# Buffering of the latent-attention key tile in a four-layer attention and FFN kernel scheduled by interleaved generators

A Trainium2 kernel in Tile, reviewed for correctness before it was run.

## The reference

~~~python
import numpy as np
import jax
import jax.numpy as jnp
def _softmax(x, axis=-1):
    return jax.nn.softmax(x, axis=axis)
def _gelu(x):
    return jax.nn.gelu(x, approximate=True)
def _silu(x):
    return jax.nn.silu(x)
def _sigmoid(x):
    return jax.nn.sigmoid(x)
def _layernorm(x, axis=-1, eps=1e-05):
    m = jnp.mean(x, axis=axis, keepdims=True)
    v = jnp.var(x, axis=axis, keepdims=True)
    return (x - m) / jnp.sqrt(v + eps)
def _scatter_add(tgt, idx, src, axis=0):
    return tgt.at[idx].add(src)
def _segment_sum(src, seg, n):
    return jax.ops.segment_sum(src, seg, n)
kernel_name = 'mk_sandwich_d2_jaxref_r8_be8f3e'
def setup_inputs(seed: int=0):
    np.random.seed(seed)
    _w = jnp.asarray
    def _L0_attn_setup():
        import jax, jax.numpy as jnp
        import numpy as np
        B, T, D, H = (1, 512, 128, 16)
        DK = D // H
        SCALE = 1.0 / float(np.sqrt(DK))
        NEG = -1000000000.0
        key = jax.random.key(seed)
        k1, k2, k3 = jax.random.split(key, 3)
        x = jax.random.normal(k1, (B, T, D), dtype=jnp.float32)
        Wqkv = jax.random.normal(k2, (3 * D, D), dtype=jnp.float32) * 0.02
        Wout = jax.random.normal(k3, (D, D), dtype=jnp.float32) * 0.02
        return {'x': x, 'Wqkv': Wqkv, 'Wout': Wout}
    _L0_attn_in = _L0_attn_setup()
    def _L0_ffn_setup():
        import jax, jax.numpy as jnp
        import numpy as np
        B, T, C = (2, 256, 128)
        H, D = (16, 64)
        CR = 8
        R = C // CR
        ROPE = D // 2
        NOPE = D - ROPE
        E, K, I, S = (8, 2, 64, 1)
        THETA = 100000.0
        EPS = 1e-05
        def _rmsnorm(x, w):
            rms = jnp.sqrt(jnp.mean(x * x, axis=-1, keepdims=True) + EPS)
            return w * (x / rms)
        def _rope(xh):
            d = xh.shape[-1]
            t = jnp.arange(xh.shape[2], dtype=jnp.float32)
            freqs = 1.0 / THETA ** (jnp.arange(0, d, 2, dtype=jnp.float32) / d)
            ang = jnp.outer(t, freqs)
            cos, sin = (jnp.cos(ang), jnp.sin(ang))
            xr = xh.reshape(xh.shape[:-1] + (d // 2, 2))
            x0, x1 = (xr[..., 0], xr[..., 1])
            rot = jnp.stack([x0 * cos - x1 * sin, x0 * sin + x1 * cos], axis=-1)
            return rot.reshape(xh.shape)
        def _attention(x, Wq, Wkva, Wkvb, Wo):
            b, t, _ = x.shape
            q = (x @ Wq).reshape(b, t, H, D).transpose(0, 2, 1, 3)
            ckv = x @ Wkva
            kv_latent, k_rope = (ckv[:, :, :R], ckv[:, :, R:])
            kv = (kv_latent @ Wkvb).reshape(b, t, H, NOPE).transpose(0, 2, 1, 3)
            k_rope = jnp.broadcast_to(k_rope[:, None, :, :], (b, H, t, ROPE))
            q_nope, q_rope = (q[..., :NOPE], q[..., NOPE:])
            q = jnp.concatenate([q_nope, _rope(q_rope)], axis=-1)
            k = jnp.concatenate([kv, _rope(k_rope)], axis=-1)
            v = jnp.concatenate([kv, jnp.zeros_like(k_rope)], axis=-1)
            att = jnp.einsum('bhqd,bhkd->bhqk', q, k) / jnp.sqrt(jnp.float32(D))
            mask = jnp.tril(jnp.ones((t, t), dtype=bool))
            att = jnp.where(mask, att, jnp.float32(-jnp.inf))
            att = jax.nn.softmax(att, axis=-1)
            y = jnp.einsum('bhqk,bhkd->bhqd', att, v)
            y = y.transpose(0, 2, 1, 3).reshape(b, t, H * D)
            return y @ Wo
        def _experts(x_flat, Wg, Wu, Wd):
            g = jax.nn.silu(jnp.einsum('nc,eci->nei', x_flat, Wg))
            u = jnp.einsum('nc,eci->nei', x_flat, Wu)
            return jnp.einsum('nei,eic->nec', g * u, Wd)
        def _moe(x, Wgate, expert_bias, Wg, Wu, Wd, sWg, sWu, sWd):
            b, t, c = x.shape
            xf = x.reshape(-1, c)
            shared = jnp.mean(_experts(xf, sWg, sWu, sWd), axis=1)
            logits = xf @ Wgate + expert_bias
            probs = jax.nn.softmax(logits, axis=-1)
            topk_p, topk_i = jax.lax.top_k(probs, K)
            topk_p = topk_p / jnp.sum(topk_p, axis=-1, keepdims=True)
            comb = jnp.sum(jax.nn.one_hot(topk_i, E, dtype=xf.dtype) * topk_p[..., None], axis=1)
            routed = jnp.einsum('ne,nec->nc', comb, _experts(xf, Wg, Wu, Wd))
            return (shared + routed).reshape(b, t, c)
        key = jax.random.key(seed)
        ks = jax.random.split(key, 16)
        w = lambda k, shp: jax.random.normal(k, shp, dtype=jnp.float32) * 0.02
        return {'x': jax.random.normal(ks[0], (B, T, C), dtype=jnp.float32), 'w_ln1': jnp.ones((C,), jnp.float32), 'Wq': w(ks[1], (C, H * D)), 'Wkva': w(ks[2], (C, R + ROPE)), 'Wkvb': w(ks[3], (R, H * NOPE)), 'Wo': w(ks[4], (H * D, C)), 'w_ln2': jnp.ones((C,), jnp.float32), 'Wgate': w(ks[5], (C, E)), 'expert_bias': jnp.zeros((E,), jnp.float32), 'Wg': w(ks[6], (E, C, I)), 'Wu': w(ks[7], (E, C, I)), 'Wd': w(ks[8], (E, I, C)), 'sWg': w(ks[9], (S, C, I)), 'sWu': w(ks[10], (S, C, I)), 'sWd': w(ks[11], (S, I, C))}
    _L0_ffn_in = _L0_ffn_setup()
    def _L1_attn_setup():
        import jax, jax.numpy as jnp
        import numpy as np
        N_HEAD = 16
        key = jax.random.key(seed)
        k1, k2 = jax.random.split(key)
        B, T, C = (4, 256, 128)
        x = jax.random.normal(k1, (B, T, C), dtype=jnp.float32)
        w_qkv = jax.random.normal(k2, (C, 3 * C), dtype=jnp.float32) * (1.0 / np.sqrt(C))
        return {'x': x, 'w_qkv': w_qkv}
    _L1_attn_in = _L1_attn_setup()
    def _L1_ffn_setup():
        import jax, jax.numpy as jnp
        import numpy as np
        D_MODEL, D_FF, RANK = (128, 512, 32)
        B, S = (4, 512)
        key = jax.random.key(seed)
        ks = jax.random.split(key, 7)
        return {'x': jax.random.normal(ks[0], (B, S, D_MODEL), dtype=jnp.float32), 'U1': jax.random.normal(ks[1], (D_MODEL, RANK), dtype=jnp.float32) * 0.02, 'V1': jax.random.normal(ks[2], (RANK, D_FF), dtype=jnp.float32) * 0.02, 'b1': jnp.zeros((D_FF,), dtype=jnp.float32), 'U2': jax.random.normal(ks[3], (D_FF, RANK), dtype=jnp.float32) * 0.02, 'V2': jax.random.normal(ks[4], (RANK, D_MODEL), dtype=jnp.float32) * 0.02, 'b2': jnp.zeros((D_MODEL,), dtype=jnp.float32)}
    _L1_ffn_in = _L1_ffn_setup()
    _d = {'L0_attn_x': _L0_attn_in['x'], 'L0_attn_Wqkv': _L0_attn_in['Wqkv'], 'L0_attn_Wout': _L0_attn_in['Wout'], 'L0_ffn_w_ln1': _L0_ffn_in['w_ln1'], 'L0_ffn_Wq': _L0_ffn_in['Wq'], 'L0_ffn_Wkva': _L0_ffn_in['Wkva'], 'L0_ffn_Wkvb': _L0_ffn_in['Wkvb'], 'L0_ffn_Wo': _L0_ffn_in['Wo'], 'L0_ffn_w_ln2': _L0_ffn_in['w_ln2'], 'L0_ffn_Wgate': _L0_ffn_in['Wgate'], 'L0_ffn_expert_bias': _L0_ffn_in['expert_bias'], 'L0_ffn_Wg': _L0_ffn_in['Wg'], 'L0_ffn_Wu': _L0_ffn_in['Wu'], 'L0_ffn_Wd': _L0_ffn_in['Wd'], 'L0_ffn_sWg': _L0_ffn_in['sWg'], 'L0_ffn_sWu': _L0_ffn_in['sWu'], 'L0_ffn_sWd': _L0_ffn_in['sWd'], 'L1_attn_w_qkv': _L1_attn_in['w_qkv'], 'L1_ffn_U1': _L1_ffn_in['U1'], 'L1_ffn_V1': _L1_ffn_in['V1'], 'L1_ffn_b1': _L1_ffn_in['b1'], 'L1_ffn_U2': _L1_ffn_in['U2'], 'L1_ffn_V2': _L1_ffn_in['V2'], 'L1_ffn_b2': _L1_ffn_in['b2']}
    _x0 = _d['L0_attn_x']
    _d['L0_attn_x'] = jax.random.normal(jax.random.fold_in(jax.random.key(seed), 1), (4, 1024, 128), dtype=_x0.dtype)
    del _x0
    return _d
def reference(L0_attn_x, L0_attn_Wqkv, L0_attn_Wout, L0_ffn_w_ln1, L0_ffn_Wq, L0_ffn_Wkva, L0_ffn_Wkvb, L0_ffn_Wo, L0_ffn_w_ln2, L0_ffn_Wgate, L0_ffn_expert_bias, L0_ffn_Wg, L0_ffn_Wu, L0_ffn_Wd, L0_ffn_sWg, L0_ffn_sWu, L0_ffn_sWd, L1_attn_w_qkv, L1_ffn_U1, L1_ffn_V1, L1_ffn_b1, L1_ffn_U2, L1_ffn_V2, L1_ffn_b2):
    def _L0_attn_ref(x, Wqkv, Wout):
        import jax, jax.numpy as jnp
        import numpy as np
        B, T, D, H = (1, 512, 128, 16)
        DK = D // H
        SCALE = 1.0 / float(np.sqrt(DK))
        NEG = -1000000000.0
        b, t, d = x.shape
        qkv = jnp.einsum('btd,ed->bte', x, Wqkv)
        qkv = qkv.reshape(b, t, 3, H, DK).transpose(2, 0, 3, 1, 4)
        q, k, v = (qkv[0], qkv[1], qkv[2])
        scores = jnp.einsum('bhtd,bhsd->bhts', q, k) * SCALE
        scores = jnp.clip(scores, -10.0, 10.0)
        mask = jnp.triu(jnp.full((t, t), NEG, dtype=scores.dtype), k=1)
        scores = scores + mask[None, None, :, :]
        attn = jax.nn.softmax(scores, axis=-1)
        out = jnp.einsum('bhts,bhsd->bhtd', attn, v)
        out = out.transpose(0, 2, 1, 3).reshape(b, t, d)
        return jnp.einsum('btd,ed->bte', out, Wout)
    def _L0_ffn_ref(x, w_ln1, Wq, Wkva, Wkvb, Wo, w_ln2, Wgate, expert_bias, Wg, Wu, Wd, sWg, sWu, sWd):
        import jax, jax.numpy as jnp
        import numpy as np
        B, T, C = (2, 256, 128)
        H, D = (16, 64)
        CR = 8
        R = C // CR
        ROPE = D // 2
        NOPE = D - ROPE
        E, K, I, S = (8, 2, 64, 1)
        THETA = 100000.0
        EPS = 1e-05
        def _rmsnorm(x, w):
            rms = jnp.sqrt(jnp.mean(x * x, axis=-1, keepdims=True) + EPS)
            return w * (x / rms)
        def _rope(xh):
            d = xh.shape[-1]
            t = jnp.arange(xh.shape[2], dtype=jnp.float32)
            freqs = 1.0 / THETA ** (jnp.arange(0, d, 2, dtype=jnp.float32) / d)
            ang = jnp.outer(t, freqs)
            cos, sin = (jnp.cos(ang), jnp.sin(ang))
            xr = xh.reshape(xh.shape[:-1] + (d // 2, 2))
            x0, x1 = (xr[..., 0], xr[..., 1])
            rot = jnp.stack([x0 * cos - x1 * sin, x0 * sin + x1 * cos], axis=-1)
            return rot.reshape(xh.shape)
        def _attention(x, Wq, Wkva, Wkvb, Wo):
            b, t, _ = x.shape
            q = (x @ Wq).reshape(b, t, H, D).transpose(0, 2, 1, 3)
            ckv = x @ Wkva
            kv_latent, k_rope = (ckv[:, :, :R], ckv[:, :, R:])
            kv = (kv_latent @ Wkvb).reshape(b, t, H, NOPE).transpose(0, 2, 1, 3)
            k_rope = jnp.broadcast_to(k_rope[:, None, :, :], (b, H, t, ROPE))
            q_nope, q_rope = (q[..., :NOPE], q[..., NOPE:])
            q = jnp.concatenate([q_nope, _rope(q_rope)], axis=-1)
            k = jnp.concatenate([kv, _rope(k_rope)], axis=-1)
            v = jnp.concatenate([kv, jnp.zeros_like(k_rope)], axis=-1)
            att = jnp.einsum('bhqd,bhkd->bhqk', q, k) / jnp.sqrt(jnp.float32(D))
            mask = jnp.tril(jnp.ones((t, t), dtype=bool))
            att = jnp.where(mask, att, jnp.float32(-jnp.inf))
            att = jax.nn.softmax(att, axis=-1)
            y = jnp.einsum('bhqk,bhkd->bhqd', att, v)
            y = y.transpose(0, 2, 1, 3).reshape(b, t, H * D)
            return y @ Wo
        def _experts(x_flat, Wg, Wu, Wd):
            g = jax.nn.silu(jnp.einsum('nc,eci->nei', x_flat, Wg))
            u = jnp.einsum('nc,eci->nei', x_flat, Wu)
            return jnp.einsum('nei,eic->nec', g * u, Wd)
        def _moe(x, Wgate, expert_bias, Wg, Wu, Wd, sWg, sWu, sWd):
            b, t, c = x.shape
            xf = x.reshape(-1, c)
            shared = jnp.mean(_experts(xf, sWg, sWu, sWd), axis=1)
            logits = xf @ Wgate + expert_bias
            probs = jax.nn.softmax(logits, axis=-1)
            topk_p, topk_i = jax.lax.top_k(probs, K)
            topk_p = topk_p / jnp.sum(topk_p, axis=-1, keepdims=True)
            comb = jnp.sum(jax.nn.one_hot(topk_i, E, dtype=xf.dtype) * topk_p[..., None], axis=1)
            routed = jnp.einsum('ne,nec->nc', comb, _experts(xf, Wg, Wu, Wd))
            return (shared + routed).reshape(b, t, c)
        x = x + _attention(_rmsnorm(x, w_ln1), Wq, Wkva, Wkvb, Wo)
        residual = x
        xn = _rmsnorm(x, w_ln2)
        x_out = _moe(xn, Wgate, expert_bias, Wg, Wu, Wd, sWg, sWu, sWd)
        return residual + x_out
    def _L1_attn_ref(x, w_qkv):
        import jax, jax.numpy as jnp
        import numpy as np
        N_HEAD = 16
        B, T, C = x.shape
        H = N_HEAD
        D = C // H
        qkv = x @ w_qkv
        q, k, v = jnp.split(qkv, 3, axis=2)
        q = q.reshape(B, T, H, D).transpose(0, 2, 1, 3)
        k = k.reshape(B, T, H, D).transpose(0, 2, 1, 3)
        v = v.reshape(B, T, H, D).transpose(0, 2, 1, 3)
        scale = np.float32(1.0 / np.sqrt(D))
        att = jnp.einsum('bhqd,bhkd->bhqk', q, k) * scale
        causal = jnp.tril(jnp.ones((T, T), dtype=bool))
        att = jnp.where(causal, att, -jnp.inf)
        att = jax.nn.softmax(att, axis=-1)
        out = jnp.einsum('bhqk,bhkd->bhqd', att, v)
        return out.transpose(0, 2, 1, 3).reshape(B, T, C)
    def _L1_ffn_ref(x, U1, V1, b1, U2, V2, b2):
        import jax, jax.numpy as jnp
        import numpy as np
        D_MODEL, D_FF, RANK = (128, 512, 32)
        B, S = (4, 512)
        P = jnp.einsum('bsd,dr->bsr', x, U1)
        H = jax.nn.gelu(jnp.einsum('bsr,rf->bsf', P, V1) + b1)
        Q = jnp.einsum('bsf,fr->bsr', H, U2)
        return jnp.einsum('bsr,rd->bsd', Q, V2) + b2
    x = L0_attn_x
    x = x + _layernorm(_L0_attn_ref(_layernorm(x, axis=-1), L0_attn_Wqkv, L0_attn_Wout), axis=-1)
    x = x + _layernorm(_L0_ffn_ref(_layernorm(x, axis=-1), L0_ffn_w_ln1, L0_ffn_Wq, L0_ffn_Wkva, L0_ffn_Wkvb, L0_ffn_Wo, L0_ffn_w_ln2, L0_ffn_Wgate, L0_ffn_expert_bias, L0_ffn_Wg, L0_ffn_Wu, L0_ffn_Wd, L0_ffn_sWg, L0_ffn_sWu, L0_ffn_sWd), axis=-1)
    x = x + _layernorm(_L1_attn_ref(_layernorm(x, axis=-1), L1_attn_w_qkv), axis=-1)
    x = x + _layernorm(_L1_ffn_ref(_layernorm(x, axis=-1), L1_ffn_U1, L1_ffn_V1, L1_ffn_b1, L1_ffn_U2, L1_ffn_V2, L1_ffn_b2), axis=-1)
    return x
_drawn_inputs = setup_inputs
def setup_inputs(seed=0):
    import zlib
    import numpy as np
    out = dict(_drawn_inputs(seed))
    spreads = {'L0_ffn_w_ln1': (1.0, 0.6),
     'L0_ffn_w_ln2': (1.0, 0.6),
     'L0_ffn_expert_bias': (0.0, 0.8),
     'L1_ffn_b1': (0.0, 0.8),
     'L1_ffn_b2': (0.0, 0.331)}
    factors = {'L0_ffn_Wq': 8.0,
     'L0_ffn_Wkva': 8.0,
     'L0_ffn_Wkvb': 8.0,
     'L0_ffn_Wo': 8.0,
     'L0_ffn_Wgate': 8.0,
     'L0_ffn_Wg': 8.0,
     'L0_ffn_Wu': 8.0,
     'L0_ffn_Wd': 8.0,
     'L0_ffn_sWg': 8.0,
     'L0_ffn_sWu': 8.0,
     'L0_ffn_sWd': 8.0,
     'L1_ffn_U1': 8.0,
     'L1_ffn_V1': 8.0,
     'L1_ffn_U2': 5.726,
     'L1_ffn_V2': 6.014}
    for name, (base, spread) in spreads.items():
        noise = np.random.default_rng([zlib.crc32(name.encode()), seed]).standard_normal(out[name].shape)
        drawn = base * np.exp(spread * noise) if base else spread * noise
        out[name] = jnp.asarray(drawn.astype(out[name].dtype))
    for name, factor in factors.items():
        out[name] = (out[name] * factor).astype(out[name].dtype)
    return out
~~~

## The kernel before

This version deadlocked:

~~~text
DeadlockException: Deadlock detected!
Tile v2l_8337 (needed by I-8338, InstMemset from kernel.py::409) is waiting for a slot of tag 'v2' of pool 'pool2' (bufs=2); all of that tag's slots are held by v2l_4657, v2l_6372.
Tile qT4_17594 (needed by I-17595, InstMemset from kernel.py::687) is waiting for a slot of tag 'qT4' (without tag= or offset=, a tile's tag is its name) of pool 'pool2' (bufs=2); all of that tag's slots are held by qT4_15897, qT4_15953.
Tile v_13260 (needed by I-13261, InstMemset from kernel.py::248) is waiting for a slot of tag 'v' (without tag= or offset=, a tile's tag is its name) of pool 'pool2' (bufs=2); all of that tag's slots are held by v_12204, v_12897.
Tile mx_7487 (needed by I-7490, InstMemset from kernel.py::272) is waiting for a slot of tag 'mx' (without tag= or offset=, a tile's tag is its name) of pool 'pool2' (bufs=2); all of that tag's slots are held by mx_6457, mx_7112.
Tile neg_7113 (needed by I-7114, InstMemset from kernel.py::437) is waiting for a slot of tag 'neg' (without tag= or offset=, a tile's tag is its name) of pool 'pool1' (bufs=1); all of that tag's slots are held by neg_6458.
Tile kT2_6335 (needed by I-6344, InstTensorTensor from kernel.py::389) is waiting for a slot of tag 'kT2' (without tag= or offset=, a tile's tag is its name) of pool 'pool1' (bufs=1); all of that tag's slots are held by kT2_4618.
[cut]
~~~

~~~python
import math
from contextlib import ExitStack
import concourse.bass as bass
import concourse.tile as tile
from concourse import mybir
from concourse._compat import with_exitstack
from concourse.masks import make_identity
F32 = mybir.dt.float32
AF = mybir.ActivationFunctionType
ALU = mybir.AluOpType
AX = mybir.AxisListType
PSUM = bass.MemoryType.PSUM
P = 128
B, T, D = 4, 1024, 128
NT = T // P
H = 16
NG = 4
DK = 8
EPS = 1e-5
E, I = 8, 64
R = 16
NEG = -1e30
LEAST = -3e38
@with_exitstack
def sandwich(ctx: ExitStack, tc: tile.TileContext, a: dict, out: bass.AP):
    nc = tc.nc
    const = ctx.enter_context(tc.tile_pool(name="const", bufs=1))
    pool1 = ctx.enter_context(tc.tile_pool(name="pool1", bufs=1))
    pool2 = ctx.enter_context(tc.tile_pool(name="pool2", bufs=2))
    pool3 = ctx.enter_context(tc.tile_pool(name="pool3", bufs=3))
    ps_s = ctx.enter_context(tc.tile_pool(name="ps_s", bufs=2, space=PSUM))
    ps_av = ctx.enter_context(tc.tile_pool(name="ps_av", bufs=2, space=PSUM))
    ps_m = ctx.enter_context(tc.tile_pool(name="ps_m", bufs=2, space=PSUM))
    def ctile(shape, name):
        return const.tile(shape, F32, tag=name, name=name)
    def load(shape, src, name):
        t = ctile(shape, name)
        nc.sync.dma_start(out=t, in_=src)
        return t
    def mtile(name):
        return ps_m.tile([P, 512], F32, tag="m", name=name)
    xs = []
    for b in range(B):
        xb = ctile([P, NT, D], f"x{b}")
        xs.append(xb)
        if b == 0:
            nc.sync.dma_start(out=xb, in_=a["L0_attn_x"][b].rearrange("(n p) d -> p n d", p=P))
    wqkv_n = pool2.tile([P, 3, D], F32, tag="ta", name="wqkv_n")
    nc.scalar.dma_start(out=wqkv_n, in_=a["L0_attn_Wqkv"].rearrange("(s p) d -> p s d", p=P))
    wout_n = pool2.tile([P, D], F32, tag="tb", name="wout_n")
    nc.scalar.dma_start(out=wout_n, in_=a["L0_attn_Wout"])
    for b in range(1, B):
        nc.sync.dma_start(out=xs[b], in_=a["L0_attn_x"][b].rearrange("(n p) d -> p n d", p=P))
    ident = ctile([P, P], "ident")
    make_identity(nc, ident)
    ones = ctile([P, 32], "ones")
    nc.gpsimd.memset(ones, 1.0)
    eps_t = ctile([P, 1], "eps_t")
    nc.gpsimd.memset(eps_t, EPS)
    cmask = ctile([P, P], "cmask")
    nc.gpsimd.memset(cmask, 0.0)
    nc.gpsimd.affine_select(
        out=cmask, in_=cmask, compare_op=ALU.is_ge, fill=NEG, base=0, pattern=[[-1, P]], channel_multiplier=1
    )
    den_sel = ctile([P, 4, 32], "den_sel")
    nc.gpsimd.memset(den_sel, 0.0)
    nc.gpsimd.affine_select(
        out=den_sel, in_=den_sel, compare_op=ALU.not_equal, fill=1.0, base=-DK, pattern=[[-32, 4], [0, 32]],
        channel_multiplier=1,
    )
    one_row = ctile([P, 1], "one_row")
    nc.vector.tensor_reduce(one_row, den_sel[:, :, 0], AX.X, ALU.add)
    m_row = ctile([P, 2], "m_row")
    nc.gpsimd.memset(m_row, 0.0)
    for j in range(2):
        nc.gpsimd.affine_select(
            out=m_row, in_=m_row, compare_op=ALU.not_equal, fill=1.0, base=-64 * j - R, pattern=[[-1, 2]],
            channel_multiplier=1,
        )
    tri = ctile([P, E, E], "tri")
    nc.gpsimd.memset(tri, 1.0)
    nc.gpsimd.affine_select(
        out=tri, in_=tri, compare_op=ALU.is_gt, fill=0.0, base=0, pattern=[[1, E], [-1, E]], channel_multiplier=0
    )
    e_sel = ctile([E, E, I], "e_sel")
    nc.gpsimd.memset(e_sel, 0.0)
    nc.gpsimd.affine_select(
        out=e_sel, in_=e_sel, compare_op=ALU.not_equal, fill=1.0, base=0, pattern=[[-1, E], [0, I]],
        channel_multiplier=1,
    )
    w1q = ctile([P, NG, 4, 32], "w1q")
    w1k = ctile([P, NG, 4, 32], "w1k")
    w1v = ctile([P, D], "w1v")
    nc.gpsimd.memset(w1q, 0.0)
    nc.gpsimd.memset(w1k, 0.0)
    psw = mtile("psw")
    for s in range(3):
        nc.tensor.transpose(psw[:, s * P : (s + 1) * P], wqkv_n[:, s, :], ident)
    for s, w in ((0, w1q), (1, w1k)):
        nc.vector.tensor_copy(
            w[:, :, :, 0:DK], psw[:, s * P : (s + 1) * P].rearrange("p (g j d) -> p g j d", g=NG, j=4)
        )
    nc.scalar.copy(w1v, psw[:, 2 * P : 3 * P])
    wout_pad = pool2.tile([P, NG, 4, 32], F32, tag="tb", name="wout_pad")
    nc.gpsimd.memset(wout_pad, 0.0)
    nc.gpsimd.tensor_copy(wout_pad[:, :, :, 0:DK], wout_n.rearrange("p (g j d) -> p g j d", g=NG, j=4))
    w1o = ctile([P, NG, D], "w1o")
    psw = mtile("psw")
    for g in range(NG):
        nc.tensor.transpose(psw[:, g * P : (g + 1) * P], wout_pad[:, g].rearrange("p j r -> p (j r)"), ident)
    nc.scalar.copy(w1o.rearrange("p g e -> p (g e)"), psw)
    col = lambda v: v.rearrange("(p o) -> p o", o=1)
    wq = load([P, H * 64], a["L0_ffn_Wq"], "wq")
    cos = load([P, T], a["rope_cos"], "cos")
    sin = load([P, T], a["rope_sin"], "sin")
    wkva = load([P, 48], a["L0_ffn_Wkva"], "wkva")
    wkvb = pool2.tile([R, H * 32], F32, tag="pT", name="wkvb")
    nc.sync.dma_start(out=wkvb, in_=a["L0_ffn_Wkvb"])
    wln1 = load([P, 1], col(a["L0_ffn_w_ln1"]), "wln1")
    wln2 = load([P, 1], col(a["L0_ffn_w_ln2"]), "wln2")
    wo_n = pool2.tile([P, NG, D], F32, tag="y", name="wo_n")
    wo_v = a["L0_ffn_Wo"].rearrange("(g j r) e -> j r g e", g=NG, j=4)
    for j in range(4):
        nc.sync.dma_start(out=wo_n[32 * j : 32 * j + 32], in_=wo_v[j, 0:32])
    wgate = load([P, E], a["L0_ffn_Wgate"], "wgate")
    ebias = load([P, E], a["L0_ffn_expert_bias"].partition_broadcast(P), "ebias")
    wg = load([P, E, I], a["L0_ffn_Wg"].rearrange("e c i -> c e i"), "wg")
    wu = load([P, E, I], a["L0_ffn_Wu"].rearrange("e c i -> c e i"), "wu")
    wd = load([P, E // 2, D], a["L0_ffn_Wd"].rearrange("(q w) i c -> (w i) q c", w=2), "wd")
    swg = load([P, I], a["L0_ffn_sWg"][0], "swg")
    swu = load([P, I], a["L0_ffn_sWu"][0], "swu")
    swd = load([I, D], a["L0_ffn_sWd"][0], "swd")
    w3_n = pool2.tile([P, 3 * D], F32, tag="ta", name="w3_n")
    nc.sync.dma_start(out=w3_n, in_=a["L1_attn_w_qkv"])
    u1 = load([P, 32], a["L1_ffn_U1"], "u1")
    v1 = load([32, 512], a["L1_ffn_V1"], "v1")
    b1 = load([P, 4], a["L1_ffn_b1"].rearrange("(f p) -> p f", p=P), "b1")
    u2 = load([P, 4, 32], a["L1_ffn_U2"].rearrange("(f p) r -> p f r", p=P), "u2")
    v2 = ctile([33, D], "v2")
    nc.sync.dma_start(out=v2[0:32], in_=a["L1_ffn_V2"])
    nc.sync.dma_start(out=v2[32:33], in_=a["L1_ffn_b2"].rearrange("(o c) -> o c", o=1))
    wq_sw = ctile([P, H, 64], "wq_sw")
    nc.gpsimd.memset(wq_sw, 0.0)
    wq_h = wq.rearrange("p (h r) -> p h r", h=H)
    for o in range(2):
        nc.gpsimd.tensor_copy(wq_sw[:, :, 32 + o : 64 : 2], wq_h[:, :, 33 - o : 64 : 2])
    blocks = pool2.tile([P, NG, 4, R], F32, tag="tb", name="blocks")
    nc.gpsimd.memset(blocks, 0.0)
    psw = mtile("psw")
    for g in range(NG):
        nc.tensor.transpose(psw[:, R * g : R * g + R], wkvb[:, P * g : P * g + P], ident[0:R, 0:R])
    for j in range(4):
        rows = slice(32 * j, 32 * j + 32)
        nc.vector.tensor_copy(blocks[rows, :, j, :], psw[rows, 0 : NG * R].rearrange("p (g c) -> p g c", g=NG))
    wqn_T = pool2.tile([P, NG, P], F32, tag="qT", name="wqn_T")
    psw = mtile("psw")
    for g in range(NG):
        wqn = pool3.tile([P, P], F32, tag="pt", name="wqn")
        nc.gpsimd.tensor_copy(wqn.rearrange("p (j r) -> p j r", j=4), wq_h[:, 4 * g : 4 * g + 4, 0:32])
        nc.tensor.transpose(psw[:, g * P : (g + 1) * P], wqn, ident)
    nc.scalar.copy(wqn_T.rearrange("p g x -> p (g x)"), psw)
    w2q = ctile([P, H, 64], "w2q")
    nc.gpsimd.memset(w2q, 0.0)
    nc.gpsimd.tensor_copy(w2q[:, :, 32:64], wq_h[:, :, 32:64])
    psw = mtile("psw")
    for g in range(NG):
        nc.tensor.matmul(
            psw[:, 64 * g : 64 * g + 64], lhsT=wqn_T[:, g, :], rhs=blocks[:, g].rearrange("p j c -> p (j c)"),
            start=True, stop=True,
        )
    nc.vector.tensor_copy(w2q[:, :, 0:R], psw[:, 0 : H * R].rearrange("p (h c) -> p h c", h=H))
    w2o = ctile([P, 2, D], "w2o")
    psw = mtile("psw")
    for g in range(NG):
        nc.tensor.matmul(
            psw[64 * (g % 2) : 64 * (g % 2) + 64, (g // 2) * P : (g // 2 + 1) * P],
            lhsT=blocks[:, g].rearrange("p j c -> p (j c)"), rhs=wo_n[:, g, :], start=True, stop=True,
        )
    nc.scalar.copy(w2o.rearrange("p s e -> p (s e)"), psw[:, 0 : 2 * D])
    wkr = ctile([P, 2, 64], "wkr")
    wkr_sw = ctile([P, 2, 64], "wkr_sw")
    nc.gpsimd.memset(wkr, 0.0)
    nc.gpsimd.memset(wkr_sw, 0.0)
    for j in range(2):
        nc.gpsimd.tensor_copy(wkr[:, j, 0:R], wkva[:, 0:R])
        nc.gpsimd.tensor_copy(wkr[:, j, 32:64], wkva[:, 16:48])
        for o in range(2):
            nc.gpsimd.tensor_copy(wkr_sw[:, j, 32 + o : 64 : 2], wkva[:, 17 - o : 48 : 2])
    w3q = ctile([P, NG, 4, 32], "w3q")
    w3k = ctile([P, NG, 4, 32], "w3k")
    w3v = ctile([P, D], "w3v")
    for s, w in ((0, w3q), (1, w3k)):
        nc.gpsimd.memset(w, 0.0)
        nc.gpsimd.tensor_copy(
            w[:, :, :, 0:DK], w3_n[:, s * D : (s + 1) * D].rearrange("p (g j d) -> p g j d", g=NG, j=4)
        )
    nc.gpsimd.tensor_copy(w3v, w3_n[:, 2 * D : 3 * D])
    def stats(src):
        mv = pool2.tile([P, NT, 2], F32, tag="mv", name="mv")
        for i in range(NT):
            st = pool3.tile([P, 6], F32, tag="st", name="st")
            nc.vector.bn_stats(st, src[:, i, :])
            nc.vector.bn_aggr(mv[:, i, :], st)
        return mv
    def inv_root(v):
        sd = pool2.tile([P, NT], F32, tag="sd", name="sd")
        nc.scalar.activation(sd, v, AF.Sqrt, bias=eps_t)
        rs = pool2.tile([P, NT], F32, tag="rs", name="rs")
        nc.vector.reciprocal(rs, sd)
        return rs
    def layernorm(dst, src):
        mv = stats(src)
        rs = inv_root(mv[:, :, 1])
        for i in range(NT):
            nc.vector.tensor_scalar(
                dst[:, i, :], src[:, i, :], mv[:, i, 0:1], rs[:, i : i + 1], ALU.subtract, ALU.mult
            )
    def rms_scaled(dst, src):
        mv = stats(src)
        ms = pool2.tile([P, NT], F32, tag="ms", name="ms")
        nc.vector.tensor_tensor(ms, mv[:, :, 0], mv[:, :, 0], ALU.mult)
        nc.vector.tensor_tensor(ms, ms, mv[:, :, 1], ALU.add)
        rs = inv_root(ms)
        for i in range(NT):
            nc.vector.tensor_scalar(dst[:, i, :], src[:, i, :], rs[:, i : i + 1], None, ALU.mult)
    def add_normed(b, y):
        t = pool2.tile([P, NT, D], F32, tag="xn", name="ynorm")
        layernorm(t, y)
        nc.gpsimd.tensor_tensor(xs[b], xs[b], t, ALU.add)
    def transposed(src, weight=None):
        xT = pool2.tile([P, T], F32, tag="xT", name="xT")
        for c in range(2):
            ps = mtile("ps_t")
            for i in range(4):
                nc.tensor.transpose(ps[:, i * P : (i + 1) * P], src[:, 4 * c + i, :], ident)
            cols = slice(512 * c, 512 * c + 512)
            if weight is None:
                nc.scalar.copy(xT[:, cols], ps)
            else:
                nc.vector.tensor_scalar(xT[:, cols], ps, weight, None, ALU.mult)
        return xT
    def normed_transposed(b):
        xn = pool2.tile([P, NT, D], F32, tag="xn", name="xn")
        layernorm(xn, xs[b])
        return transposed(xn)
    def values8(xT, w, g):
        v = pool2.tile([P, NT, 4, 32], F32, tag="v", name="v")
        nc.gpsimd.memset(v[:, :, :, DK : DK + 1], 1.0)
        nc.gpsimd.memset(v[:, :, :, DK + 1 : 32], 0.0)
        ps = mtile("ps_v")
        for kt in range(NT):
            nc.tensor.matmul(
                ps[:, kt * 32 : (kt + 1) * 32], lhsT=xT[:, kt * P : (kt + 1) * P], rhs=w[:, 32 * g : 32 * g + 32],
                start=True, stop=True,
            )
        nc.scalar.copy(v[:, :, :, 0:DK], ps[:, 0 : NT * 32].rearrange("p (t j d) -> p t j d", t=NT, j=4))
        return v
    def project8(dst, w, g, xT, evacuate):
        for c in range(2):
            cols = slice(512 * c, 512 * c + 512)
            ps = mtile("ps_p")
            nc.tensor.matmul(
                ps, lhsT=w[:, g].rearrange("p j r -> p (j r)"), rhs=xT[:, cols], start=True, stop=True
            )
            evacuate(dst[:, cols], ps)
    def drop_future(pt, q0):
        nc.gpsimd.affine_select(
            out=pt[:, :, q0 : q0 + P], in_=pt[:, :, q0 : q0 + P], compare_op=ALU.is_ge, fill=0.0, base=0,
            pattern=[[0, 2], [1, P]], channel_multiplier=-1,
        )
    def row_maxima(mx, q_rows, k_rows):
        nc.gpsimd.memset(mx[:, 0:4, :, :, 1:2], LEAST)
        for qt in range(NT):
            last = qt // 4
            for c in range(last + 1):
                n = min(512, (qt + 1) * P - 512 * c)
                for pp in range(2):
                    ps = ps_s.tile([P, 2, 512], F32, tag="s", name="ps_q")
                    for jj in range(2):
                        nc.tensor.matmul(
                            ps[:, jj, 0:n], lhsT=q_rows(pp, jj)[:, qt * P : (qt + 1) * P],
                            rhs=k_rows(pp, jj)[:, 512 * c : 512 * c + n], start=True, stop=True,
                        )
                    if c == last:
                        diag = ps[:, :, n - P : n]
                        nc.vector.tensor_tensor(
                            diag, diag, cmask.unsqueeze(1).to_broadcast([P, 2, P]), ALU.add
                        )
                    nc.vector.tensor_reduce(mx[:, qt, pp, :, c], ps[:, :, 0:n], AX.X, ALU.max)
                    yield
    def attend(scores, weights, accumulate, finish):
        for qb in range(2):
            last = 4 * qb + 3
            acc = None
            for kt in range(last + 1):
                q0 = max(0, kt * P - 512 * qb)
                for pp in range(2):
                    ps = ps_s.tile([P, 2, 512], F32, tag="s", name="ps_k")
                    scores(ps, pp, kt, 512 * qb, q0)
                    pt = pool3.tile([P, 2, 512], F32, tag="pt", name="pt")
                    weights(pt[:, :, q0:512], ps[:, :, q0:512])
                    if kt >= 4 * qb:
                        drop_future(pt, q0)
                    acc = accumulate(acc, pt, pp, kt, q0, last)
                    yield
            finish(acc, qb)
            yield
    def accumulate8(v):
        def step(acc, pt, pp, kt, q0, last):
            if acc is None:
                acc = ps_av.tile([P, 512], F32, tag="av", name="av")
            for jj in range(2):
                j = 2 * pp + jj
                nc.tensor.matmul(
                    acc[32 * j : 32 * j + 32, q0:512], lhsT=v[:, kt, j, :], rhs=pt[:, jj, q0:512],
                    start=kt == 0, stop=kt == last, tile_position=(0, 32 * j),
                )
            return acc
        return step
    def first(b):
        st = {}
        def front(g):
            if g == 0:
                st["xT"] = normed_transposed(b)
                st["attT"] = pool1.tile([P, NG, T], F32, tag="attT", name="attT")
                yield
            qT = pool2.tile([P, T], F32, tag="qT", name="qT")
            kT = pool2.tile([P, T], F32, tag="kT", name="kT")
            scale = 1.0 / float(math.sqrt(DK))
            project8(qT, w1q, g, st["xT"], lambda o, i: nc.scalar.activation(o, i, AF.Copy, scale=scale))
            yield
            project8(kT, w1k, g, st["xT"], lambda o, i: nc.scalar.copy(o, i))
            yield
            st["qkv"] = qT, kT, values8(st["xT"], w1v, g)
            yield
        def back(g):
            qT, kT, v = st["qkv"]
            def scores(ps, pp, kt, q_at, q0):
                for jj in range(2):
                    r = slice(32 * (2 * pp + jj), 32 * (2 * pp + jj) + DK)
                    nc.tensor.matmul(
                        ps[:, jj, q0:512], lhsT=kT[r, kt * P : (kt + 1) * P], rhs=qT[r, q_at + q0 : q_at + 512],
                        start=True, stop=True,
                    )
            def weights(o, ps):
                nc.vector.tensor_scalar(o, ps, 10.0, -10.0, ALU.min, ALU.max)
                nc.scalar.activation(o, o, AF.Exp)
            def finish(acc, qb):
                num = pool2.tile([P, 512], F32, tag="ta", name="num")
                nc.scalar.copy(num, acc)
                den = mtile("den")
                nc.tensor.matmul(
                    den, lhsT=den_sel.rearrange("p j r -> p (j r)"), rhs=num, start=True, stop=True
                )
                rec = pool2.tile([P, 512], F32, tag="tb", name="rec")
                nc.vector.reciprocal(rec, den)
                nc.gpsimd.tensor_tensor(st["attT"][:, g, 512 * qb : 512 * qb + 512], num, rec, ALU.mult)
            yield from attend(scores, weights, accumulate8(v), finish)
            if g == NG - 1:
                y = pool2.tile([P, NT, D], F32, tag="y", name="y")
                yield from out_projection(st["attT"], w1o, lambda c, ps: nc.scalar.copy(y[:, 4 * c : 4 * c + 4, :], ps))
                add_normed(b, y)
                yield
        return front, back
    def out_projection(attT, w, evacuate):
        for c in range(2):
            ps = mtile("ps_o")
            for i in range(4):
                tok = slice((4 * c + i) * P, (4 * c + i + 1) * P)
                n = w.shape[1]
                for g in range(n):
                    nc.tensor.matmul(
                        ps[:, i * P : (i + 1) * P], lhsT=attT[:, g, tok], rhs=w[:, g, :],
                        start=g == 0, stop=g == n - 1,
                    )
            evacuate(c, ps.rearrange("p (i e) -> p i e", i=4))
            yield
    def roped(dst, w, w_sw, xT):
        for c in range(2):
            cols = slice(512 * c, 512 * c + 512)
            pa = mtile("pa")
            nc.tensor.matmul(pa, lhsT=w, rhs=xT[:, cols], start=True, stop=True)
            ta = pool2.tile([P, 512], F32, tag="ta", name="ta")
            nc.vector.tensor_tensor(ta, pa, cos[:, cols], ALU.mult)
            pb = mtile("pb")
            nc.tensor.matmul(pb, lhsT=w_sw, rhs=xT[:, cols], start=True, stop=True)
            tb = pool2.tile([P, 512], F32, tag="tb", name="tb")
            nc.vector.tensor_tensor(tb, pb, sin[:, cols], ALU.mult)
            nc.gpsimd.tensor_tensor(dst[:, cols], ta, tb, ALU.add)
    def second(b):
        st = {}
        def prepare():
            x0 = pool2.tile([P, NT, D], F32, tag="y", name="x0")
            layernorm(x0, xs[b])
            yield
            xr = pool2.tile([P, NT, D], F32, tag="xn", name="xr")
            rms_scaled(xr, x0)
            yield
            xT = transposed(xr, wln1)
            yield
            kT = pool1.tile([P, 2, T], F32, tag="kT2", name="kT2")
            flat = lambda w: w.rearrange("p j r -> p (j r)")
            roped(kT[:, 0], flat(wkr), flat(wkr_sw), xT)
            yield
            for pp in (1, 0):
                nc.gpsimd.tensor_scalar(kT[:, pp], kT[:, 0], m_row[:, pp : pp + 1], None, ALU.add)
            yield
            v = pool2.tile([P, NT, 32], F32, tag="v2", name="v2l")
            nc.gpsimd.memset(v[:, :, R : R + 1], 1.0)
            nc.gpsimd.memset(v[:, :, R + 1 : 32], 0.0)
            ps = mtile("ps_v2")
            for kt in range(NT):
                nc.tensor.matmul(
                    ps[:, kt * R : (kt + 1) * R], lhsT=xT[:, kt * P : (kt + 1) * P], rhs=wkva[:, 0:R],
                    start=True, stop=True,
                )
            nc.scalar.copy(v[:, :, 0:R], ps[:, 0 : NT * R].rearrange("p (t c) -> p t c", t=NT))
            yield
            att = pool1.tile([P, NT, H * R], F32, tag="att", name="att")
            st.update(x0=x0, xT=xT, kT=kT, v=v, att=att)
            yield
        def front(g):
            if g == 0:
                yield from prepare()
            qT = pool2.tile([P, 2, T], F32, tag="qT", name="qT2")
            for pp in range(2):
                pair = 2 * g + pp
                roped(
                    qT[:, pp], w2q[:, 2 * pair : 2 * pair + 2].rearrange("p h r -> p (h r)"),
                    wq_sw[:, 2 * pair : 2 * pair + 2].rearrange("p h r -> p (h r)"), st["xT"],
                )
                yield
            kT = st["kT"]
            rows = lambda t: lambda pp, jj: t[64 * jj : 64 * jj + 64, pp]
            mx = pool2.tile([P, NT, 2, 2, 2], F32, tag="mx", name="mx")
            neg = pool1.tile([P, NT, P], F32, tag="neg", name="neg")
            nc.gpsimd.memset(neg, 0.0)
            yield from row_maxima(mx, rows(qT), rows(kT))
            for pp in range(2):
                nc.vector.tensor_reduce(neg[:, :, R + pp : P : 64], mx[:, :, pp], AX.X, ALU.max, negate=True)
            for c in range(2):
                cols = slice(512 * c, 512 * c + 512)
                ps = mtile("ps_n")
                for i in range(4):
                    nc.tensor.transpose(ps[:, i * P : (i + 1) * P], neg[:, 4 * c + i, :], ident)
                for pp in range(2):
                    nc.vector.tensor_tensor(qT[:, pp, cols], ps, qT[:, pp, cols], ALU.add)
            st["q"] = qT
            yield
        def back(g):
            qT, kT, v = st["q"], st["kT"], st["v"]
            def scores(ps, pp, kt, q_at, q0):
                for jj in range(2):
                    r = slice(64 * jj, 64 * jj + 64)
                    nc.tensor.matmul(
                        ps[:, jj, q0:512], lhsT=kT[r, pp, kt * P : (kt + 1) * P],
                        rhs=qT[r, pp, q_at + q0 : q_at + 512], start=True, stop=True,
                    )
            def accumulate(acc, pt, pp, kt, q0, last):
                if acc is None:
                    acc = ps_av.tile([P, 512], F32, tag="av", name="av2")
                for jj in range(2):
                    j = 2 * pp + jj
                    nc.tensor.matmul(
                        acc[32 * j : 32 * j + 32, q0:512], lhsT=v[:, kt, :], rhs=pt[:, jj, q0:512],
                        start=kt == 0, stop=kt == last, tile_position=(0, 32 * j),
                    )
                return acc
            def finish(acc, qb):
                num = pool2.tile([P, 512], F32, tag="ta", name="num")
                nc.scalar.copy(num, acc)
                ps = mtile("ps_a")
                for i in range(4):
                    nc.tensor.transpose(ps[:, i * P : (i + 1) * P], num[:, i * P : (i + 1) * P], ident)
                ps4 = ps.rearrange("p (i j r) -> p i j r", i=4, j=4)
                rec = pool2.tile([P, 4, 4], F32, tag="rec3", name="rec2")
                nc.vector.reciprocal(rec, ps4[:, :, :, R])
                nc.vector.tensor_tensor(
                    st["att"][:, 4 * qb : 4 * qb + 4, 64 * g : 64 * g + 64].rearrange("p i (j c) -> p i j c", j=4),
                    ps4[:, :, :, 0:R], rec.unsqueeze(3).to_broadcast([P, 4, 4, R]), ALU.mult,
                )
            yield from attend(
                scores, lambda o, ps: nc.scalar.activation(o, ps, AF.Exp, scale=0.125), accumulate, finish
            )
            if g == NG - 1:
                attT = pool1.tile([P, 2, T], F32, tag="attT", name="attT2")
                for s in range(2):
                    for c in range(2):
                        ps = mtile("ps_at")
                        for i in range(4):
                            nc.tensor.transpose(
                                ps[:, i * P : (i + 1) * P], st["att"][:, 4 * c + i, s * P : (s + 1) * P], ident
                            )
                        nc.scalar.copy(attT[:, s, 512 * c : 512 * c + 512], ps)
                    yield
                st["attT"] = attT
                yield from experts()
        def experts():
            x2 = st["x0"]
            def residual(c, ps):
                t = slice(4 * c, 4 * c + 4)
                nc.vector.tensor_tensor(x2[:, t, :], ps, x2[:, t, :], ALU.add)
            yield from out_projection(st["attT"], w2o, residual)
            xr = pool2.tile([P, NT, D], F32, tag="xn", name="xr2")
            rms_scaled(xr, x2)
            yield
            xT = transposed(xr, wln2)
            yield
            combT = gates(xT)
            yield
            for c in range(2):
                cols = slice(512 * c, 512 * c + 512)
                h = pool1.tile([P, 5, 512], F32, tag="h", name="h")
                for pr in range(5):
                    n = P if pr < 4 else I
                    both = lambda w: w[:, 2 * pr : 2 * pr + 2].rearrange("p e i -> p (e i)")
                    pg = mtile("pg")
                    nc.tensor.matmul(
                        pg[0:n], lhsT=both(wg) if pr < 4 else swg, rhs=xT[:, cols], start=True, stop=True
                    )
                    sg = pool2.tile([P, 512], F32, tag="ta", name="sg")
                    nc.scalar.activation(sg[0:n], pg[0:n], AF.Silu)
                    pu = mtile("pu")
                    nc.tensor.matmul(
                        pu[0:n], lhsT=both(wu) if pr < 4 else swu, rhs=xT[:, cols], start=True, stop=True
                    )
                    if pr == 4:
                        nc.vector.tensor_tensor(h[0:n, pr, :], sg[0:n], pu[0:n], ALU.mult)
                    else:
                        gu = pool2.tile([P, 512], F32, tag="tb", name="gu")
                        nc.vector.tensor_tensor(gu, sg, pu, ALU.mult)
                        pc = mtile("pc")
                        nc.tensor.matmul(pc, lhsT=both(e_sel), rhs=combT[:, cols], start=True, stop=True)
                        nc.vector.tensor_tensor(h[:, pr, :], gu, pc, ALU.mult)
                    yield
                py = mtile("py")
                for i in range(4):
                    tok = slice(i * P, (i + 1) * P)
                    for pr in range(4):
                        nc.tensor.matmul(py[:, tok], lhsT=h[:, pr, tok], rhs=wd[:, pr, :], start=pr == 0, stop=False)
                    nc.tensor.matmul(py[:, tok], lhsT=h[0:I, 4, tok], rhs=swd, start=False, stop=True)
                t = slice(4 * c, 4 * c + 4)
                nc.vector.tensor_tensor(
                    x2[:, t, :], py.rearrange("p (i e) -> p i e", i=4), x2[:, t, :], ALU.add
                )
                yield
            add_normed(b, x2)
            yield
        def gates(xT):
            ps = mtile("ps_g")
            for i in range(NT):
                nc.tensor.matmul(
                    ps[:, i * E : (i + 1) * E], lhsT=xT[:, i * P : (i + 1) * P], rhs=wgate, start=True, stop=True
                )
            g8 = lambda name: pool1.tile([P, NT, E], F32, tag=name, name=name)
            g1 = lambda name: pool1.tile([P, NT], F32, tag=name, name=name)
            spread = lambda t: t.unsqueeze(2).to_broadcast([P, NT, E])
            lg = g8("lg")
            nc.vector.tensor_tensor(
                lg, ps[:, 0 : NT * E].rearrange("p (t e) -> p t e", t=NT),
                ebias.unsqueeze(1).to_broadcast([P, NT, E]), ALU.add,
            )
            top = g1("top")
            nc.vector.tensor_reduce(top, lg, AX.X, ALU.max)
            nc.vector.tensor_tensor(lg, lg, spread(top), ALU.subtract)
            pe = g8("pe")
            nc.scalar.activation(pe, lg, AF.Exp)
            tot = g1("tot")
            nc.vector.tensor_reduce(tot, pe, AX.X, ALU.add)
            rtot = g1("rtot")
            nc.vector.reciprocal(rtot, tot)
            pr = g8("pr")
            nc.vector.tensor_tensor(pr, pe, spread(rtot), ALU.mult)
            mine = pr.unsqueeze(3).to_broadcast([P, NT, E, E])
            other = pr.unsqueeze(2).to_broadcast([P, NT, E, E])
            gt = pool2.tile([P, NT, E, E], F32, tag="ta", name="gt")
            eq = pool2.tile([P, NT, E, E], F32, tag="tb", name="eq")
            nc.vector.tensor_tensor(gt, other, mine, ALU.is_gt)
            nc.vector.tensor_tensor(eq, other, mine, ALU.is_equal)
            nc.vector.tensor_tensor(eq, eq, tri.unsqueeze(1).to_broadcast([P, NT, E, E]), ALU.mult)
            nc.vector.tensor_tensor(gt, gt, eq, ALU.add)
            rank = g8("rank")
            nc.vector.tensor_reduce(rank, gt, AX.X, ALU.add)
            kept = g8("kept")
            nc.vector.tensor_scalar(kept, rank, 1.5, None, ALU.is_lt)
            nc.vector.tensor_tensor(kept, kept, pr, ALU.mult)
            two = g1("two")
            nc.vector.tensor_reduce(two, kept, AX.X, ALU.add)
            rtwo = g1("rtwo")
            nc.vector.reciprocal(rtwo, two)
            comb = g8("comb")
            nc.vector.tensor_tensor(comb, kept, spread(rtwo), ALU.mult)
            combT = pool2.tile([E, T], F32, tag="nT", name="combT")
            for c in range(2):
                ps = mtile("ps_ct")
                for i in range(4):
                    nc.tensor.transpose(ps[0:E, i * P : (i + 1) * P], comb[:, 4 * c + i, :], ident)
                nc.scalar.copy(combT[:, 512 * c : 512 * c + 512], ps[0:E, :])
            return combT
        return front, back
    def third(b):
        st = {}
        def front(g):
            if g == 0:
                st["xT"] = normed_transposed(b)
                st["y"] = pool2.tile([P, NT, D], F32, tag="y", name="y3")
                yield
            qT = pool2.tile([P, T], F32, tag="qT", name="qT")
            kT = pool2.tile([P, T], F32, tag="kT", name="kT")
            project8(qT, w3q, g, st["xT"], lambda o, i: nc.scalar.copy(o, i))
            yield
            project8(kT, w3k, g, st["xT"], lambda o, i: nc.vector.tensor_scalar(o, i, one_row, None, ALU.add))
            yield
            v = values8(st["xT"], w3v, g)
            yield
            rows = lambda t: lambda pp, jj: t[64 * pp + 32 * jj : 64 * pp + 32 * jj + DK]
            mx = pool2.tile([P, NT, 2, 2, 2], F32, tag="mx", name="mx")
            neg = pool1.tile([P, NT, P], F32, tag="neg", name="neg")
            nc.gpsimd.memset(neg, 0.0)
            yield from row_maxima(mx, rows(qT), rows(kT))
            nc.vector.tensor_reduce(
                neg[:, :, DK:P:32], mx.rearrange("p t a j c -> p t (a j) c"), AX.X, ALU.max, negate=True
            )
            qm = pool2.tile([P, T], F32, tag="nT", name="qm")
            for c in range(2):
                cols = slice(512 * c, 512 * c + 512)
                ps = mtile("ps_n")
                for i in range(4):
                    nc.tensor.transpose(ps[:, i * P : (i + 1) * P], neg[:, 4 * c + i, :], ident)
                nc.vector.tensor_tensor(qm[:, cols], ps, qT[:, cols], ALU.add)
            st["qkv"] = qm, kT, v
            yield
        def back(g):
            qm, kT, v = st["qkv"]
            scale = float(1.0 / math.sqrt(DK))
            def scores(ps, pp, kt, q_at, q0):
                for jj in range(2):
                    r = slice(32 * (2 * pp + jj), 32 * (2 * pp + jj) + DK + 1)
                    nc.tensor.matmul(
                        ps[:, jj, q0:512], lhsT=kT[r, kt * P : (kt + 1) * P], rhs=qm[r, q_at + q0 : q_at + 512],
                        start=True, stop=True,
                    )
            def finish(acc, qb):
                num = pool2.tile([P, 512], F32, tag="ta", name="num")
                nc.scalar.copy(num, acc)
                ps = mtile("ps_a")
                for i in range(4):
                    nc.tensor.transpose(ps[:, i * P : (i + 1) * P], num[:, i * P : (i + 1) * P], ident)
                ps4 = ps.rearrange("p (i j r) -> p i j r", i=4, j=4)
                rec = pool2.tile([P, 4, 4], F32, tag="rec3", name="rec3")
                nc.vector.reciprocal(rec, ps4[:, :, :, DK])
                nc.vector.tensor_tensor(
                    st["y"][:, 4 * qb : 4 * qb + 4, 32 * g : 32 * g + 32].rearrange("p i (j d) -> p i j d", j=4),
                    ps4[:, :, :, 0:DK], rec.unsqueeze(3).to_broadcast([P, 4, 4, DK]), ALU.mult,
                )
            yield from attend(
                scores, lambda o, ps: nc.scalar.activation(o, ps, AF.Exp, scale=scale), accumulate8(v), finish
            )
            if g == NG - 1:
                add_normed(b, st["y"])
                yield
        return front, back
    def fourth(b):
        def front(g):
            return
            yield
        def back(g):
            xT = normed_transposed(b)
            yield
            y = pool2.tile([P, NT, D], F32, tag="y", name="y4")
            for c in range(2):
                cols = slice(512 * c, 512 * c + 512)
                ps = mtile("ps_r")
                nc.tensor.matmul(ps[0:32, :], lhsT=u1, rhs=xT[:, cols], start=True, stop=True)
                pT = pool2.tile([32, 512], F32, tag="pT", name="pT")
                nc.scalar.copy(pT, ps[0:32, :])
                h = pool1.tile([P, 5, 512], F32, tag="h", name="h4")
                for f in range(4):
                    ph = mtile("ph")
                    nc.tensor.matmul(ph, lhsT=v1[:, f * P : (f + 1) * P], rhs=pT, start=True, stop=True)
                    nc.scalar.activation(h[:, f, :], ph, AF.Gelu_apprx_tanh, bias=b1[:, f : f + 1])
                    yield
                pq = mtile("pq")
                for f in range(4):
                    nc.tensor.matmul(pq[0:32, :], lhsT=u2[:, f, :], rhs=h[:, f, :], start=f == 0, stop=f == 3)
                qT = pool2.tile([33, 512], F32, tag="qT4", name="qT4")
                nc.gpsimd.memset(qT[32:33, :], 1.0)
                nc.scalar.copy(qT[0:32, :], pq[0:32, :])
                po = mtile("po")
                for i in range(4):
                    tok = slice(i * P, (i + 1) * P)
                    nc.tensor.matmul(po[:, tok], lhsT=qT[:, tok], rhs=v2, start=True, stop=True)
                nc.scalar.copy(y[:, 4 * c : 4 * c + 4, :], po.rearrange("p (i e) -> p i e", i=4))
                yield
            add_normed(b, y)
            nc.sync.dma_start(out=out[b].rearrange("(n p) d -> p n d", p=P), in_=xs[b])
            yield
        return front, back
    order = []
    for layer in (first, second, third):
        for b in range(B):
            front, back = layer(b)
            order += [(front, back, g) for g in range(NG)]
            if layer is third and b > 0:
                order.append((*fourth(b - 1), 0))
    order.append((*fourth(B - 1), 0))
    ahead = None
    for front, back, g in order:
        running = [x for x in (ahead, front(g)) if x is not None]
        while running:
            running = [x for x in running if next(x, x) is not x]
        ahead = back(g)
    for _ in ahead:
        pass
_INS = [
    "L0_attn_x", "L0_attn_Wqkv", "L0_attn_Wout", "L0_ffn_w_ln1", "L0_ffn_Wq", "L0_ffn_Wkva", "L0_ffn_Wkvb",
    "L0_ffn_Wo", "L0_ffn_w_ln2", "L0_ffn_Wgate", "L0_ffn_expert_bias", "L0_ffn_Wg", "L0_ffn_Wu", "L0_ffn_Wd",
    "L0_ffn_sWg", "L0_ffn_sWu", "L0_ffn_sWd", "L1_attn_w_qkv", "L1_ffn_U1", "L1_ffn_V1", "L1_ffn_b1",
    "L1_ffn_U2", "L1_ffn_V2", "L1_ffn_b2",
]
def _rope_tables(np):
    freqs = np.float32(1.0) / np.float32(100000.0) ** (np.arange(0, 32, 2, dtype=np.float32) / np.float32(32))
    ang = np.outer(freqs, np.arange(T, dtype=np.float32)).astype(np.float32)
    cos, sin = np.ones((2, 64, T), np.float32), np.zeros((2, 64, T), np.float32)
    for o in range(2):
        cos[:, 32 + o :: 2] = np.cos(ang)
        sin[:, 32 + o :: 2] = np.sin(ang) if o else -np.sin(ang)
    return cos.reshape(P, T), sin.reshape(P, T)
def kernel(**inputs):
    import numpy as np
    import concourse.bacc as bacc
    from concourse.bass_utils import run_bass_kernel_spmd
    nc = bacc.Bacc("TRN2", target_bir_lowering=False, num_devices=1)
    given = {n: np.ascontiguousarray(inputs[n]) for n in _INS}
    given["rope_cos"], given["rope_sin"] = _rope_tables(np)
    arrays, aps = {}, {}
    for name, v in given.items():
        arrays[f"in_{name}_dram"] = v
        aps[name] = nc.dram_tensor(
            f"in_{name}_dram", v.shape, mybir.dt.from_np(v.dtype), kind="ExternalInput"
        ).ap()
    out = nc.dram_tensor("out_0_dram", (B, T, D), F32, kind="ExternalOutput").ap()
    with tile.TileContext(nc) as tc:
        sandwich(tc, aps, out)
    r = run_bass_kernel_spmd(nc, [arrays], core_ids=[0])
    return r.results[0]["out_0_dram"]
~~~

## The change

The kernel runs two attention layers, a latent-attention MoE layer and a low-rank FFN over four batches. Each group's score and value work (`back`) is interleaved with the next group's projections and row maxima (`front`). The second layer builds its keys once per batch in `prepare`, which overlaps the last `back` of the previous batch. The change takes that key tile from the two-slot tag `kT` of `pool2`, already used by the other attention layers, so the next batch's keys can be written while the previous batch's are still read. SBUF use stays the same.

~~~diff
--- before.py
+++ after.py
@@ -397,9 +397,9 @@
             rms_scaled(xr, x0)
             yield
             xT = transposed(xr, wln1)
             yield
-            kT = pool1.tile([P, 2, T], F32, tag="kT2", name="kT2")
+            kT = pool2.tile([P, 2, T], F32, tag="kT", name="kT2")
             flat = lambda w: w.rearrange("p j r -> p (j r)")
             roped(kT[:, 0], flat(wkr), flat(wkr_sw), xT)
             yield
             for pp in (1, 0):
~~~

## The check

The check is the build for the chip, then a run in the instruction-level simulator with its race detector on. The run must end, and the outputs must be finite and agree with the reference within bounds. The ways it can end:

A. it passes
B. a data race: two accesses to the same memory (SBUF, PSUM or DRAM) that nothing orders, a PSUM bank conflict among them
C. a semaphore race: a wait that different increments can meet, or an increment or clear that is not ordered with a wait and can change what the wait sees
D. deadlock or hang: instructions wait on each other for ever, whether the build finds the cycle, the simulator stops, or the run times out
E. NaN or inf turns up in an output or on the way
F. wrong values: finite, but they differ from the reference by more than the check allows
G. a read of memory that was never written or still holds another tile's data, or an access out of bounds
H. the build refuses the kernel: no space, an operand or instruction that the hardware rules do not allow, or a check of the builder such as low-precision accumulation
I. the chip stops the program with an error

## The review, before the run

**Why the old version stopped.** `back(3)` of batch b reads `kT2` for 24 score steps. `prepare` of batch b+1 writes its `kT2` at its fourth step. With one slot, that write waits for the score steps of `back(3)` to end. `row_maxima` of batch b+1 needs the new keys, and its `ps_q` tiles stand before the remaining `ps_k` tiles of tag `s`. That closes a cycle. The other waiters in the message, such as early memsets of `v2l`, `qT4`, `v`, `mx` and `neg`, follow from it.

**Tag `kT` after the change.** Program order is a feasible schedule if every first write finds at most one older live tile of the tag.
- First to second layer: group 3 of batch 3 is live. Group 2's tile ended with `back(2)`, so `kT2` of batch 0 gets that slot.
- Within the second layer, no other `kT` is written between batches. Batch b+1 takes the slot that batch b-1 left.
- Second to third layer: group 0's `kT` takes batch 2's slot. Group 1's takes batch 3's, whose last reader is `back(3)`, finished before `front(1)` starts.

Two slots suffice throughout.

**Other tags, same test.**
- `attT` and `att` get their first write in a `finish` or after `attend`, after the older tile's last read. `neg` and `h` live inside one generator.
- `y`: at most `x0` of two batches, or `y` plus `x0`.
- `xT`: the experts' tile plus the next batch's. `xn`: at most one per generator across a yield.
- `nT`: `combT` of batch 3 plus `qm` of group 0.
- `qT`, `v`, `v2`: current plus next.
- `ta`, `tb`, `m`, `s`, `pt`: none is live across a yield in the main loop. `av` holds one accumulator at a time.

The work is therefore never blocked at its earliest instruction.

**Space.** `kT` grows from 2×4 KiB to 2×8 KiB and the 8 KiB in `pool1` goes away, so the sum is unchanged. It is about 211,000 bytes per partition against about 208 KiB. PSUM is 4+2+2 = 8 banks.

**Key tile contents.** `roped` fills `kT[:, 0]`. The loop `for pp in (1, 0)` reads plane 0 before updating it in place. `m_row` places ones at rows 16/80 and 17/81, matching `neg[:, :, R + pp : P : 64]`. Plane 1 is written before any read. First- and third-layer tiles use only half a slot and read only what they wrote.

**Closures.** `st["qkv"]`, `st["q"]` and `st["kT"]` are read at the first `next` of `back`. `ahead` is stepped before `front(g)`, so the next group has not overwritten them.

**PSUM accumulation.** The four column groups of `acc` lie in separate quadrants. `kt == 0` starts with `q0 == 0`, so every column is started. In `py` and `out_projection`, groups sharing a bank run one after another, so clearing the bank's written bits (the Trainium skill, "PSUM — Partial Sum Buffer") harms none.

**Uninitialised reads.** `mx` for `qt < 4` has its second column set by `LEAST`. `pt` is read only from `q0`. `h` plane 4 is read on 64 partitions, as written. The pads of `v` are set.

**Numerics.** The first layer clips to ±10. The others subtract the causal row maximum, so the denominators are near or above 1. Masked future scores may exceed the maximum by roughly 30 in the exponent, which stays finite, and `drop_future` replaces them. The rope signs, the absorbed `Wkvb` products and the top-2 ranking with `tri` agree with the reference. A near-tie in the gate could flip a token, but this is improbable in fp32.

**Least trusted.** The interleaving of second-layer `back(3)` with the next `front(0)` deserves the least trust, since it has the most overlapping lifetimes. After that come the stages behind scheduling, which the previous version never reached.

Chances: A 80%, B 2%, C 1%, D 6%, E 2%, F 4%, G 2%, H 2%, I 1%.

Forecast: A

## The result

The version passed the check. It also gave the right result on a Trainium2 chip.

## Why

The two runs differ in one line. With `kT = pool1.tile([P, 2, T], F32, tag="kT2", name="kT2")` the build deadlocked. With the tag `kT` of `pool2` it built, ran and agreed with the reference. So the single slot of `kT2` was necessary to the deadlock; the other listed waiters are gone with no change to their own tags.

**Order in the code.** The driver steps `ahead` first and `front(g)` second in each trip of `while running`. Take `back(3)` of one batch beside `front(0)` of the next.
- `attend` gives 8 score steps, a `finish`, 16 score steps and a `finish`. The old key tile is last read in trip 25.
- `prepare` yields after `x0`, `xr` and `xT`, so the new key tile is first written in trip 4.
- Trips 5 to 7 are the `m_row` step, `v` and `att`. Trips 8 and 9 are the two `qT2` halves. The first `ps_q` of `row_maxima` is in trip 10, after that trip's `ps_k`.

Before the change the waiter's first write (trip 4) stood ahead of the holder's last read (trip 25). The write needed the score matmuls of trips 11 to 25. Their `ps_k` tiles share tag `s` with the `ps_q` of trip 10 and come after it. That `ps_q` reads the new keys. This closes a cycle.

**After the change.** The write in trip 4 needs the older of two slots.
- Entering the second layer, that slot held group 2's `kT`, whose `back(2)` has ended.
- Between batches it held the keys of the batch before the running one. For batch 1 there is no such batch, and it held group 3's `kT` of the first layer, whose `back(3)` has ended.
- Entering the third layer, group 0's `kT` takes batch 2's slot while batch 3's keys are being read. Group 1's `kT` takes batch 3's slot, and `front(1)` starts only after that `back(3)` is exhausted.

A third `kT` written beside a running `back`, for example one shared by keys and another tile of the second layer, could bring the wait back.

**Space.** Tag `kT` grows from two slots of 4 KiB to two of 8 KiB per partition, and the 8 KiB of `kT2` goes. Keeping the pool1 tile and adding a second would have cost 8 KiB more, which by the review's sum (about 211,000 bytes of about 208 KiB) does not fit; this was not run.

**Key planes.** `for pp in (1, 0)` makes plane 1 from the untouched plane 0. In the order `(0, 1)`, plane 1 would carry two ones, and its scores would be lowered by both heads' maxima. Softmax cancels a constant shift per query, so it would show through underflow, overflow or added rounding error (not run).

**Accumulators.** `start=kt == 0` is issued for four interleaved heads in one bank. Each writes `acc[32 * j : 32 * j + 32, ...]`, one whole quadrant. The Trainium skill, "PSUM — Partial Sum Buffer", says a starting matmul clears the written bits of its bank in the quadrants it writes. On a chip, two heads in one quadrant could lose partial sums without an error. `kt == 0` has `q0` equal to 0, so it covers every column.

**Unwritten memory.** For `qt` below 4 only `c == 0` is written. `nc.gpsimd.memset(mx[:, 0:4, :, :, 1:2], LEAST)` fills the other column before the reduction reads it. Without that line the reduction would read bytes that no instruction had written for that tile.

**Not settled.** The message is cut, so which cycle the builder met first is unknown. The `s` route suffices by itself, but tags `ta` and `tb` were blocked as well. The runs give no error margin, no timing and nothing about other inputs, such as near-ties in the gate.

## On a chip

This version also gave the right result on a Trainium2 chip, so for these inputs little stays open. By the Trainium skill, "PSUM — Partial Sum Buffer", PSUM data and written bits persist from the previous kernel. In this code every accumulation group begins with a `start=True` matmul, so it does not lean on that state.

## The review in hindsight

The forecast was right. The deciding step was the slot count for tag `kT` at the three places where a layer or batch changes: "every first write finds at most one older live tile of the tag". It also named the old cycle correctly, through `ps_q` standing before the remaining `ps_k` tiles of tag `s`. Its line "Batch b+1 takes the slot that batch b-1 left" does not hold for b = 0, where the slot was left by group 3 of the first layer; the count of two is unaffected.

One step was asserted and not worked out: "Masked future scores may exceed the maximum by roughly 30 in the exponent". No line or input bound is given for that number. The run bears out that no NaN or inf turned up, and says nothing of the number. The list of other tags was also brief, with no trip numbers, although the interleaving was called the least trusted place. Counting trip 4 for the write, trip 10 for the first `ps_q` and trip 25 for the last key read would have made the old cycle explicit; the other tags need the same count.

## What to carry to other kernels

When two generators are interleaved, number the trips and compare the first write of each new tile with the last read of the tile whose slot it needs. If the first write comes earlier and another shared tag, here `s`, puts its dependants ahead of the remaining reads, one slot deadlocks. When a tile moves to a shared tag, count the live tiles at every change of layer and batch, and recompute the space, since the slot takes the size of the largest tile.
